# Layer-0 mixture: per-expert token-weight sums moved from the Vector engine to the Scalar engine, with new hand-offs for the buffers involved

A Trainium2 kernel in raw Bass, reviewed for correctness before it was run.

## The reference

~~~python
import numpy as np
import jax
import jax.numpy as jnp
def _softmax(x, axis=-1):
    return jax.nn.softmax(x, axis=axis)
def _gelu(x):
    return jax.nn.gelu(x, approximate=True)
def _silu(x):
    return jax.nn.silu(x)
def _sigmoid(x):
    return jax.nn.sigmoid(x)
def _layernorm(x, axis=-1, eps=1e-05):
    m = jnp.mean(x, axis=axis, keepdims=True)
    v = jnp.var(x, axis=axis, keepdims=True)
    return (x - m) / jnp.sqrt(v + eps)
def _scatter_add(tgt, idx, src, axis=0):
    return tgt.at[idx].add(src)
def _segment_sum(src, seg, n):
    return jax.ops.segment_sum(src, seg, n)
kernel_name = 'mk_seq_preln_d2_jaxref_r8_3889a9'
def setup_inputs(seed: int=0):
    np.random.seed(seed)
    _w = jnp.asarray
    def _L0_attn_setup():
        import jax, jax.numpy as jnp
        import numpy as np
        import math
        D_MODEL = 256
        NUM_HEAD = 16
        HEAD_DIM = D_MODEL // NUM_HEAD
        def _trunc_normal(key, shape, std):
            return jax.random.truncated_normal(key, -3.0, 3.0, shape, dtype=jnp.float32) * std
        key = jax.random.key(seed)
        kx, kp, ko = jax.random.split(key, 3)
        b, s = (4, 256)
        x = jax.random.normal(kx, (b, s, D_MODEL), dtype=jnp.float32)
        sigma_p = math.sqrt(2.0 / (D_MODEL + 3 * D_MODEL))
        w_project = _trunc_normal(kp, (3 * D_MODEL, D_MODEL), sigma_p)
        sigma_o = math.sqrt(2.0 / (D_MODEL + D_MODEL))
        w_out = _trunc_normal(ko, (D_MODEL, D_MODEL), sigma_o)
        return {'x': x, 'w_project': w_project, 'w_out': w_out}
    _L0_attn_in = _L0_attn_setup()
    def _L0_ffn_setup():
        import jax, jax.numpy as jnp
        import numpy as np
        TOP_K = 2
        key = jax.random.key(seed)
        k1, k2, k3, k4, k5 = jax.random.split(key, 5)
        B, S, H, O, E = (2, 128, 256, 256, 8)
        hidden_states = jax.random.normal(k1, (B, S, H), dtype=jnp.float32)
        router_w = jax.random.normal(k2, (O * E, H), dtype=jnp.float32) * 0.02
        router_b = jnp.zeros((O * E,), dtype=jnp.float32)
        expert_w = jax.random.normal(k3, (E, O, H), dtype=jnp.float32) * 0.02
        expert_b = jnp.zeros((E, O), dtype=jnp.float32)
        return {'hidden_states': hidden_states, 'router_w': router_w, 'router_b': router_b, 'expert_w': expert_w, 'expert_b': expert_b}
    _L0_ffn_in = _L0_ffn_setup()
    def _L1_attn_setup():
        import jax, jax.numpy as jnp
        import numpy as np
        NUM_HEADS = 16
        NUM_KV_HEADS = 4
        HEAD_DIM = 128
        HIDDEN = 256
        SEQ = 256
        BATCH = 2
        Q_PER_GROUP = NUM_HEADS // NUM_KV_HEADS
        GROUP_SIZE = (Q_PER_GROUP + 2) * HEAD_DIM
        TOTAL_PROJ = NUM_KV_HEADS * GROUP_SIZE
        key = jax.random.key(seed)
        k1, k2, k3 = jax.random.split(key, 3)
        x = jax.random.normal(k1, (SEQ, BATCH, HIDDEN), dtype=jnp.float32)
        w_qkv = jax.random.normal(k2, (TOTAL_PROJ, HIDDEN), dtype=jnp.float32) * 0.02
        w_proj = jax.random.normal(k3, (HIDDEN, NUM_HEADS * HEAD_DIM), dtype=jnp.float32) * 0.02
        return {'x': x, 'w_qkv': w_qkv, 'w_proj': w_proj}
    _L1_attn_in = _L1_attn_setup()
    def _L1_ffn_setup():
        import jax, jax.numpy as jnp
        import numpy as np
        BLOCK_SIZE = 32
        HIDDEN_SIZE = 256
        MLP_DIM = 2048
        NVFP4_LUT = jnp.array([0.0, 0.5, 1.0, 1.5, 2.0, 3.0, 4.0, 6.0, 0.0, -0.5, -1.0, -1.5, -2.0, -3.0, -4.0, -6.0], dtype=jnp.float32)
        def dequant_nvfp4(W_packed, scales, block=BLOCK_SIZE):
            N = W_packed.shape[0]
            low = W_packed & 15
            high = W_packed >> 4 & 15
            idx = jnp.stack([low, high], axis=-1).reshape(N, -1)
            vals = NVFP4_LUT[idx]
            K = vals.shape[1]
            vals = vals.reshape(N, K // block, block) * scales[:, :, None]
            return vals.reshape(N, K)
        key = jax.random.key(seed)
        ks = jax.random.split(key, 7)
        x = jax.random.normal(ks[0], (4, 32, HIDDEN_SIZE), dtype=jnp.float32)
        gate_W_packed = jax.random.randint(ks[1], (MLP_DIM, HIDDEN_SIZE // 2), 0, 32, dtype=jnp.int32)
        gate_scales = jax.random.uniform(ks[2], (MLP_DIM, HIDDEN_SIZE // BLOCK_SIZE), dtype=jnp.float32) * 0.1 + 0.001
        up_W_packed = jax.random.randint(ks[3], (MLP_DIM, HIDDEN_SIZE // 2), 0, 32, dtype=jnp.int32)
        up_scales = jax.random.uniform(ks[4], (MLP_DIM, HIDDEN_SIZE // BLOCK_SIZE), dtype=jnp.float32) * 0.1 + 0.001
        down_W_packed = jax.random.randint(ks[5], (HIDDEN_SIZE, MLP_DIM // 2), 0, 32, dtype=jnp.int32)
        down_scales = jax.random.uniform(ks[6], (HIDDEN_SIZE, MLP_DIM // BLOCK_SIZE), dtype=jnp.float32) * 0.1 + 0.001
        return {'x': x, 'gate_W_packed': gate_W_packed, 'gate_scales': gate_scales, 'up_W_packed': up_W_packed, 'up_scales': up_scales, 'down_W_packed': down_W_packed, 'down_scales': down_scales}
    _L1_ffn_in = _L1_ffn_setup()
    _d = {'L0_attn_x': _L0_attn_in['x'], 'L0_attn_w_project': _L0_attn_in['w_project'], 'L0_attn_w_out': _L0_attn_in['w_out'], 'L0_ffn_router_w': _L0_ffn_in['router_w'], 'L0_ffn_router_b': _L0_ffn_in['router_b'], 'L0_ffn_expert_w': _L0_ffn_in['expert_w'], 'L0_ffn_expert_b': _L0_ffn_in['expert_b'], 'L1_attn_w_qkv': _L1_attn_in['w_qkv'], 'L1_attn_w_proj': _L1_attn_in['w_proj'], 'L1_ffn_gate_W_packed': _L1_ffn_in['gate_W_packed'], 'L1_ffn_gate_scales': _L1_ffn_in['gate_scales'], 'L1_ffn_up_W_packed': _L1_ffn_in['up_W_packed'], 'L1_ffn_up_scales': _L1_ffn_in['up_scales'], 'L1_ffn_down_W_packed': _L1_ffn_in['down_W_packed'], 'L1_ffn_down_scales': _L1_ffn_in['down_scales']}
    _x0 = _d['L0_attn_x']
    _d['L0_attn_x'] = jax.random.normal(jax.random.fold_in(jax.random.key(seed), 1), (4, 512, 256), dtype=_x0.dtype)
    del _x0
    return _d
def reference(L0_attn_x, L0_attn_w_project, L0_attn_w_out, L0_ffn_router_w, L0_ffn_router_b, L0_ffn_expert_w, L0_ffn_expert_b, L1_attn_w_qkv, L1_attn_w_proj, L1_ffn_gate_W_packed, L1_ffn_gate_scales, L1_ffn_up_W_packed, L1_ffn_up_scales, L1_ffn_down_W_packed, L1_ffn_down_scales):
    def _L0_attn_ref(x, w_project, w_out):
        import jax, jax.numpy as jnp
        import numpy as np
        import math
        D_MODEL = 256
        NUM_HEAD = 16
        HEAD_DIM = D_MODEL // NUM_HEAD
        def _trunc_normal(key, shape, std):
            return jax.random.truncated_normal(key, -3.0, 3.0, shape, dtype=jnp.float32) * std
        b, s, d = x.shape
        qkv = jnp.einsum('bsd,od->bso', x, w_project)
        qkv = qkv.reshape(b, s, 3, NUM_HEAD, HEAD_DIM)
        qkv = jnp.transpose(qkv, (2, 0, 3, 1, 4))
        q, k, v = (qkv[0], qkv[1], qkv[2])
        att = jnp.einsum('bhqd,bhkd->bhqk', q, k) / math.sqrt(HEAD_DIM)
        causal = jnp.triu(jnp.ones((s, s), dtype=bool), k=1)
        att = jnp.where(causal[None, None, :, :], jnp.float32(-1000000000.0), att)
        att = jax.nn.softmax(att, axis=-1)
        out = jnp.einsum('bhqk,bhkd->bhqd', att, v)
        out = jnp.transpose(out, (0, 2, 1, 3)).reshape(b, s, d)
        return jnp.einsum('bsd,od->bso', out, w_out)
    def _L0_ffn_ref(hidden_states, router_w, router_b, expert_w, expert_b):
        import jax, jax.numpy as jnp
        import numpy as np
        TOP_K = 2
        B, S, H = hidden_states.shape
        E, O, _ = expert_w.shape
        T = B * S
        h = hidden_states.reshape(T, H)
        logits = (h @ router_w.T + router_b).reshape(T, O, E)
        probs = jax.nn.softmax(logits.astype(jnp.float32), axis=-1)
        w, sel = jax.lax.top_k(probs, TOP_K)
        w = w / jnp.sum(w, axis=-1, keepdims=True)
        w = w.astype(h.dtype)
        t_idx = jnp.arange(T)[:, None, None]
        c = jnp.zeros((T, E), dtype=h.dtype).at[t_idx, sel].add(w)
        expert_out = jnp.einsum('th,eoh->teo', h, expert_w) + expert_b[None, :, :]
        final = jnp.einsum('te,teo->to', c, expert_out)
        return final.reshape(B, S, O)
    def _L1_attn_ref(x, w_qkv, w_proj):
        import jax, jax.numpy as jnp
        import numpy as np
        NUM_HEADS = 16
        NUM_KV_HEADS = 4
        HEAD_DIM = 128
        HIDDEN = 256
        SEQ = 256
        BATCH = 2
        Q_PER_GROUP = NUM_HEADS // NUM_KV_HEADS
        GROUP_SIZE = (Q_PER_GROUP + 2) * HEAD_DIM
        TOTAL_PROJ = NUM_KV_HEADS * GROUP_SIZE
        s, b, _ = x.shape
        qkv = jnp.einsum('sbh,ph->sbp', x, w_qkv)
        qkv = qkv.reshape(s, b, NUM_KV_HEADS, GROUP_SIZE)
        q = qkv[..., :Q_PER_GROUP * HEAD_DIM].reshape(s, b, NUM_HEADS, HEAD_DIM)
        k = qkv[..., Q_PER_GROUP * HEAD_DIM:(Q_PER_GROUP + 1) * HEAD_DIM]
        v = qkv[..., (Q_PER_GROUP + 1) * HEAD_DIM:]
        q = q.transpose(1, 2, 0, 3)
        k = jnp.repeat(k.transpose(1, 2, 0, 3), Q_PER_GROUP, axis=1)
        v = jnp.repeat(v.transpose(1, 2, 0, 3), Q_PER_GROUP, axis=1)
        scale = 1.0 / jnp.sqrt(jnp.asarray(HEAD_DIM, dtype=x.dtype))
        scores = jnp.einsum('bhsd,bhtd->bhst', q, k) * scale
        attn = jax.nn.softmax(scores, axis=-1)
        out = jnp.einsum('bhst,bhtd->bhsd', attn, v)
        out = out.transpose(2, 0, 1, 3).reshape(s, b, NUM_HEADS * HEAD_DIM)
        return jnp.einsum('sbe,he->sbh', out, w_proj)
    def _L1_ffn_ref(x, gate_W_packed, gate_scales, up_W_packed, up_scales, down_W_packed, down_scales):
        import jax, jax.numpy as jnp
        import numpy as np
        BLOCK_SIZE = 32
        HIDDEN_SIZE = 256
        MLP_DIM = 2048
        NVFP4_LUT = jnp.array([0.0, 0.5, 1.0, 1.5, 2.0, 3.0, 4.0, 6.0, 0.0, -0.5, -1.0, -1.5, -2.0, -3.0, -4.0, -6.0], dtype=jnp.float32)
        def dequant_nvfp4(W_packed, scales, block=BLOCK_SIZE):
            N = W_packed.shape[0]
            low = W_packed & 15
            high = W_packed >> 4 & 15
            idx = jnp.stack([low, high], axis=-1).reshape(N, -1)
            vals = NVFP4_LUT[idx]
            K = vals.shape[1]
            vals = vals.reshape(N, K // block, block) * scales[:, :, None]
            return vals.reshape(N, K)
        B, S, H = x.shape
        xt = x.reshape(B * S, H)
        Wg = dequant_nvfp4(gate_W_packed, gate_scales)
        Wu = dequant_nvfp4(up_W_packed, up_scales)
        Wd = dequant_nvfp4(down_W_packed, down_scales)
        gate = jnp.einsum('th,nh->tn', xt, Wg)
        up = jnp.einsum('th,nh->tn', xt, Wu)
        gelu = jnp.tanh(0.7978845608028654 * (gate + 0.044715 * gate ** 3)) * gate * 0.5 + gate * 0.5
        inter = gelu * up
        out = jnp.einsum('tn,hn->th', inter, Wd)
        return out.reshape(B, S, H)
    x = L0_attn_x
    x = x + _L0_attn_ref(_layernorm(x, axis=-1), L0_attn_w_project, L0_attn_w_out)
    x = x + _L0_ffn_ref(_layernorm(x, axis=-1), L0_ffn_router_w, L0_ffn_router_b, L0_ffn_expert_w, L0_ffn_expert_b)
    x = x + _L1_attn_ref(_layernorm(x, axis=-1), L1_attn_w_qkv, L1_attn_w_proj)
    x = x + _L1_ffn_ref(_layernorm(x, axis=-1), L1_ffn_gate_W_packed, L1_ffn_gate_scales, L1_ffn_up_W_packed, L1_ffn_up_scales, L1_ffn_down_W_packed, L1_ffn_down_scales)
    return x
_drawn_inputs = setup_inputs
def setup_inputs(seed=0):
    import zlib
    import numpy as np
    out = dict(_drawn_inputs(seed))
    spreads = {'L0_ffn_router_b': (0.0, 0.1), 'L0_ffn_expert_b': (0.0, 0.1)}
    factors = {'L1_attn_w_qkv': 8.0, 'L1_attn_w_proj': 8.0}
    for name, (base, spread) in spreads.items():
        noise = np.random.default_rng([zlib.crc32(name.encode()), seed]).standard_normal(out[name].shape)
        drawn = base * np.exp(spread * noise) if base else spread * noise
        out[name] = jnp.asarray(drawn.astype(out[name].dtype))
    for name, factor in factors.items():
        out[name] = (out[name] * factor).astype(out[name].dtype)
    return out
~~~

## The kernel before

This version passed the check below.

Parts that the change does not touch are left out, as marked.

~~~python
from contextlib import ExitStack
from itertools import chain, islice
import numpy as np
import concourse.bass as bass
from concourse import mybir
F32 = mybir.dt.float32
F32R = mybir.dt.float32r
BF16 = mybir.dt.bfloat16
I32 = mybir.dt.int32
ALU = mybir.AluOpType
ACT = mybir.ActivationFunctionType
AX_X = mybir.AxisListType.X
P = 128
B = 4
S = 512
D = 256
KC = D // P
G = S // P
BANK = 512
EPS = 1e-5
class Store:
    def __init__(self, nc, stack):
        self.nc, self.stack = nc, stack
    def sb(self, name, shape, dt, side="left"):
        return self.stack.enter_context(self.nc.sbuf_tensor(name, shape, dt, side=side))
    def sem(self, name):
        return self.stack.enter_context(self.nc.semaphore(name))
# ... lines 28 to 46 left out
E = 8
EO = E * D
H1 = 16
KV = 4
HQ = H1 // KV
HD1 = 128
GROUP = (HQ + 2) * HD1
NW = KV * GROUP
FF = 2048
UC = 256
NC = FF // UC
DQ = 11
class Dequant:
# ... lines 60 to 76 left out
    def pieces(self, dve, n, parity, use, w_lo, w_hi):
# ... lines 78 to 87 left out
        return [made(k, ins) for k, ins in enumerate([
# ... lines 89 to 94 left out
            lambda: dve.scalar_tensor_tensor(mag, code, 6.0, mag, ALU.max, ALU.add),
            lambda: dve.scalar_tensor_tensor(mag, mag, -16.0, s, ALU.add, ALU.mult),
            lambda: dve.tensor_tensor(i32, i32, self.sign, ALU.bitwise_xor),
            lambda: dve.tensor_scalar(w_hi, mag, 0.5, None, ALU.mult),
            lambda: dve.scalar_tensor_tensor(w_lo, mag, 0.5, w_hi, ALU.mult, ALU.subtract),
        ])]
H0 = 16
HD0 = D // H0
HG = 4
NG = H0 // HG
HB = 32
STK = 4 * HD0
SHIFT = 96
NEG = -3.0e38
# ... lines 109 to 119 left out
PREPARE = [("xT", 0), ("xT", 1), ("qk", 0), ("qk", 1), ("qk", 2), ("qk", 3)]
START = PREPARE + max_work(0) + max_work(1)[:2] + [("turn", 0)] + max_work(1)[2:]
# ... lines 122 to 146 left out
def layer0_attention(nc, glob, A):
    X, ps, ident, identb = glob["X"], glob["ps"], glob["ident"], glob["identb"]
    passed_dve, passed_pool, passed_sp = glob["passed"]
    scratch_q, scratch_k = glob["scratch_q"], glob["scratch_k"]
    with ExitStack() as stack:
# ... lines 152 to 178 left out
        EQ = EO // B
# ... lines 180 to 186 left out
        NEXT = 9
        STACKED = 16 * 8
# ... lines 189 to 200 left out
        MAXB, STB, PVB, SELB = (0, 1), (2, 4), 6, 7
        BATCH_WORK = sum(map(len, bank_work(False, False)))
        def bank(n, width=BANK, off=0):
            return ps[:, n * BANK + off:n * BANK + off + width]
        ST_UNITS = [(0, (0, 1)), (0, (2, 3)), (1, (0, 1)), (1, (2, 3)), (2, (0, 1, 2, 3)), (3, (0, 1, 2, 3))]
# ... lines 206 to 215 left out
        LAST_WORK = len(START) - 2 + BATCH_WORK * (B - 1) + sum(map(len, bank_work(False, True)))
# ... lines 217 to 222 left out
        with nc.Block() as block:
# ... lines 224 to 291 left out
            def _(pool):
# ... lines 293 to 298 left out
                pool.wait_ge(const, 3)
                pool.affine_select(out=maskneg[:, :], in_=maskneg[:, :], compare_op=ALU.is_ge, fill=NEG, base=0,
                                   pattern=[[-1, P]], channel_multiplier=1).then_inc(const, 1)
                pool.affine_select(out=sel[:, :].rearrange("p (h r) -> p h r", r=HB),
# ... lines 303 to 305 left out
                def split_next(b):
                    def after(n, ins):
                        def piece():
                            if n is not None:
                                wait_alone(pool, s_next, NEXT * b + n, passed_pool)
                            ins().then_inc(s_next, 1)
                        return piece
                    r_hi, r_lo, e_hi, e_lo = (q[:, b] for q in quarters)
                    def first():
                        wait_alone(pool, load_next, 32 * b + 32, passed_pool)
                        pool.tensor_copy(r_hi, w_next[:, 0, :, :]).then_inc(s_next, 1)
                    def first_bias():
                        wait_alone(pool, load_b, 32 * b + 32, passed_pool)
                        if not (isinstance(b, int) and b == 0):
                            wait_alone(pool, s_b3, 96 * b, passed_pool)
                        pool.tensor_copy(b_part[:, 0, :], b_next[:, :]).then_inc(s_next, 1)
                    return [
                        first,
                        after(None, lambda: pool.tensor_copy(e_hi, w_next[:, 1, :, :])),
                        first_bias,
                        after(1, lambda: pool.tensor_tensor(r_lo, w_next[:, 0, :, :], r_hi.bitcast(F32), ALU.subtract)),
                        after(2, lambda: pool.tensor_tensor(e_lo, w_next[:, 1, :, :], e_hi, ALU.subtract)),
                        after(3, lambda: pool.tensor_tensor(b_next[:, :], b_next[:, :], b_part[:, 0, :], ALU.subtract)),
                        after(6, lambda: pool.tensor_copy(b_part[:, 1, :], b_next[:, :])),
                        after(7, lambda: pool.tensor_tensor(b_next[:, :], b_next[:, :], b_part[:, 1, :], ALU.subtract)),
                        after(8, lambda: pool.tensor_copy(b_part[:, 2, :], b_next[:, :])),
                    ]
                def root(b):
                    wait_alone(pool, s_mv, G * b + G, passed_pool)
                    pool.tensor_scalar(rstd[:, :], mv[:, :, 1], EPS, None, ALU.add).then_inc(s_rstd, 1)
                    wait_alone(pool, s_rstd, 2 * b + 1, passed_pool)
                    pool.tensor_tensor(rstd[:, :], rstd[:, :], half[:, :], ALU.pow).then_inc(s_rstd, 1)
                root(0)
# ... lines 339 to 344 left out
                def batch(b, first, last):
# ... lines 346 to 348 left out
                    for g in range(NG):
                        for u, (kt, heads) in enumerate(ST_UNITS):
                            wait_alone(pool, s_exp, 6 * (NG * b + g) + u + 1, passed_pool)
                            t = pt[kt][:, heads[0]:heads[-1] + 1, 0:P]
                            pool.affine_select(out=t, in_=t, compare_op=ALU.is_ge, fill=0.0, base=0,
                                               pattern=[[0, len(heads)], [1, P]],
                                               channel_multiplier=-1).then_inc(s_msk, 1)
# ... lines 356 to 478 left out
            def _(act):
                act.wait_ge(load, 16)
                act.activation(w_hi[:, :, :], w_f[:, :, :], ACT.Copy).then_inc(wsplit_hi, 1)
                act.wait_ge(const_v, 3)
                def take(b, n, parity, kind, arg):
                    if kind == "xT":
                        act.wait_ge(s_work, n + 1)
                        act.activation(xT_hi[:, arg, :], bank(MAXB[parity]), ACT.Copy).then_inc(s_xhi, 1)
                    if kind == "qk":
                        act.wait_ge(s_work, n + 1)
                        reach(act, s_scr, 64 * b)
                        act.activation(qk_hi[:, arg, :], bank(MAXB[parity]), ACT.Copy,
                                       scale=(HD0 ** -0.5 if arg < 2 else 1.0)).then_inc(s_qkhi, 1)
                for n, (kind, arg) in enumerate(START):
# ... lines 493 to 502 left out
                def batch(b, first, last):
                    for g, order, n, odd in schedule(b, first, last):
# ... lines 505 to 513 left out
                        reach(act, s_oT, t)
                        act.activation(o_raw[:, :], bank(PVB), ACT.Copy).then_inc(s_raw, 1)
                all_batches(act, batch)
            @block.vector
            def _(dve):
# ... lines 519 to 533 left out
                def normalised(b):
                    dve.wait_ge(s_rstd, 2 * b + 2)
                    for g in range(G):
                        dve.tensor_scalar(xn[:, g, :], X[:, b, g, :], mv[:, g, 0:1], rstd[:, g:g + 1],
                                          ALU.subtract, ALU.mult).then_inc(s_xn, 1)
                def take(b, n, parity, kind, arg, ahead, t_next=0):
                    src = bank(MAXB[parity])
# ... lines 541 to 543 left out
                    elif kind == "qk":
                        dve.wait_ge(s_qkhi, 4 * ahead + arg + 1)
                        reach(dve, s_scr, 64 * ahead)
                        ins = dve.scalar_tensor_tensor(qk_lo[:, arg, :], src, (HD0 ** -0.5 if arg < 2 else 1.0),
                                                       qk_hi[:, arg, :], ALU.mult, ALU.subtract)
                    elif kind == "v":
                        dve.wait_ge(s_work, n + 1)
                        ins = dve.tensor_copy(v[:, 2 * arg:2 * arg + 2, :, 0:HD0],
                                              src.rearrange("p (t h d) -> p t h d", t=2, d=HD0))
                    elif kind == "turn":
                        dve.wait_ge(s_work, n + 1)
                        reach(dve, s_shift, 32 * t_next)
                        dve.tensor_scalar(mt_hi[:, :], src[0:HG * G, 0:P], -1.0, None, ALU.mult).then_inc(s_mthi, 1)
                        dve.wait_ge(s_mthi, t_next + 1)
                        ins = dve.scalar_tensor_tensor(mt_lo[:, :], src[0:HG * G, 0:P], -1.0, mt_hi[:, :], ALU.mult,
                                                       ALU.subtract)
                    elif kind == "proj":
# ... lines 561 to 584 left out
                def normalise(t, g, q):
                    dve.wait_ge(s_den, t + 1)
                    dve.reciprocal(rec[:, P * q:P * (q + 1)], bank(SELB, P, P * q)).then_inc(s_rec, 1)
                    if q == G - 1:
                        dve.wait_ge(s_rec, G * (t + 1))
                        dve.tensor_tensor(oT[:, g, :], o_raw[:, :], rec[:, :], ALU.mult).then_inc(s_oT, 1)
                normalised(0)
                for n, (kind, arg) in enumerate(START):
# ... lines 593 to 611 left out
NU = EO // BANK
STEP = 1.5 * 2.0 ** -22
ZERO_STEP = 2.0 ** -100
# ... lines 615 to 619 left out
    wait_alone(pool, s_rstd, 2 * i + 1, passed)
    pool.tensor_tensor(rstd[:, :], rstd[:, :], half[:, :], ALU.pow).then_inc(s_rstd, 1)
def layer0_mixture(nc, glob, A):
    X, ps, ident = glob["X"], glob["ps"], glob["ident"]
    passed_dve, passed_pool, _ = glob["passed"]
    with ExitStack() as stack:
        st = Store(nc, stack)
        rw_hi, rw_lo, ew_hi, ew_lo = (glob[n] for n in ("rw_hi", "rw_lo", "ew_hi", "ew_lo"))
        b3 = glob["stage"][0:4, :, :]
        q_next = st.sb("q_next", [P, KC, NW // B], F32)
        p_next = st.sb("p_next", [P, H1 // B, D], F32)
        wq_q = [w[:, :, :].rearrange("p c (q n) -> p q c n", q=B) for w in (glob["wq_hi"], glob["wq_lo"])]
        wp_q = [w[:, :, :].rearrange("p (q h) n -> p q h n", q=B) for w in (glob["wp_hi"], glob["wp_lo"])]
        ones4 = st.sb("ones4", [4, P], BF16)
        ties = st.sb("ties", [P, E, P], BF16)
        mag = st.sb("mag_logits", [P, E, D], BF16)
        stats = st.sb("stats1", [P, 4, 6], F32)
        mv = st.sb("mv1", [P, 4, 2], F32)
        rstd = st.sb("rstd1", [P, 4], F32)
        half = st.sb("half1", [P, 4], F32)
        xn = st.sb("xn1", [P, 4, D], F32)
        xr_hi = st.sb("xr_hi", [P, KC, S], F32R)
        xr_lo = st.sb("xr_lo", [P, KC, S], F32R)
        xf = st.sb("xf", [P, KC, S], F32)
        xb_hi = [st.sb(f"xb_hi{n}", [P, KC, P], BF16) for n in range(2)]
        xb_lo = [st.sb(f"xb_lo{n}", [P, KC, P], BF16) for n in range(2)]
        lg = [st.sb(f"lg{n}", [P, E, D], F32) for n in range(2)]
        far, wt = st.sb("far", [P, E, D], F32), st.sb("wt", [P, E, D], F32)
        s4, h4 = st.sb("s4", [P, 4, D], F32), st.sb("h4", [P, 4, D], F32)
        h2, a2, c2 = (st.sb(n, [P, 2, D], F32) for n in ("h2", "a2", "c2"))
        m1, n1, c1, m2, both, mid = (st.sb(n, [P, D], F32) for n in ("m1", "n1", "c1", "m2", "both", "mid"))
        cw = [st.sb(f"cw{n}", [P, E], F32) for n in range(2)]
        load_next, s_next, const = st.sem("load_next1"), st.sem("next1"), st.sem("const1")
        NEXT = 2
        s_next_hi = st.sem("next1_hi")
        s_stat, s_mv, s_rstd = st.sem("stat1"), st.sem("mv1s"), st.sem("rstd1s")
        s_xn, s_tp, s_xhi, s_xlo = st.sem("xn1s"), st.sem("tp1"), st.sem("xhi1"), st.sem("xlo1")
        s_xbhi, s_xblo = st.sem("xb1hi"), st.sem("xb1lo")
        s_rt, s_lg, s_top = st.sem("router"), st.sem("logits"), st.sem("topk")
        s_mid, s_far, s_wt, s_cw = st.sem("from_middle"), st.sem("from_second"), st.sem("sigmoids"), st.sem("token_weights")
        s_c, s_u = st.sem("summed"), st.sem("experts")
        s_abs, s_pert = st.sem("magnitudes"), st.sem("ties_broken")
        TOP = 12
        def bank(n, width=BANK, off=0):
            return ps[:, n * BANK + off:n * BANK + off + width]
        def over_experts(a, experts=E):
            return a[:, :].rearrange("p (o n) -> p o n", o=1).to_broadcast([P, experts, D])
        def all_batches(eng, batch):
            batch(0, True, False)
            with eng.Fori(1, B - 1) as b:
                batch(b, False, False)
            batch(B - 1, False, True)
        def tiles(b, last):
            for t in range(4):
                yield t, 4 * b + t, ((b, t + 1) if t < 3 else None if last else (b + 1, 0))
        with nc.Block() as block:
            @block.sync
            def _(sp):
                def batch(b, first, last):
                    reach(sp, s_next, NEXT * b)
                    sp.dma_start(q_next[:, :, :], A["w_qkv"].rearrange("(c p) (q n) -> q p c n", p=P, q=B)[b]
                                 ).then_inc(load_next, 16)
                    sp.dma_start(p_next[:, :, :], A["w_proj"].rearrange("(q h p) n -> q p h n", p=P, q=B)[b]
                                 ).then_inc(load_next, 16)
                all_batches(sp, batch)
            @block.gpsimd
            def _(pool):
                pool.memset(half[:, :], -0.5).then_inc(const, 1)
                pool.memset(ones4[:, :], 1.0).then_inc(const, 1)
                for e in range(E):
                    pool.tensor_scalar(ties[:, e, :], glob["identb"][:, :], tie_break(e), None, ALU.mult).then_inc(const, 1)
                def split_next(b, k):
                    wait_alone(pool, s_next_hi, 2 * b + k + 1, passed_pool)
                    w, (hi, lo) = ((q_next, wq_q), (p_next, wp_q))[k]
                    pool.tensor_tensor(lo[:, b], w[:, :, :], hi[:, b], ALU.subtract).then_inc(s_next, 1)
                def tile_low(n, t):
                    wait_alone(pool, s_xbhi, n + 1, passed_pool)
                    pool.tensor_tensor(xb_lo[t % 2][:, :, :], xf[:, :, P * t:P * (t + 1)], xb_hi[t % 2][:, :, :],
                                       ALU.subtract).then_inc(s_xblo, 1)
                def from_middle(n, t):
                    wait_alone(pool, s_top, TOP * n + TOP, passed_pool)
                    if not isinstance(n, int) or n:
                        wait_alone(pool, s_cw, E * n, passed_pool)
                    pool.tensor_tensor(wt[:, :, :], lg[t % 2][:, :, :], over_experts(mid), ALU.subtract).then_inc(s_mid, 1)
                rstd_ops(pool, mv, rstd, half, s_mv, s_rstd, 0, passed_pool)
                tile_low(0, 0)
                from_middle(0, 0)
                def batch(b, first, last):
                    for t, n, after in tiles(b, last):
                        if t == 1 and not last:
                            rstd_ops(pool, mv, rstd, half, s_mv, s_rstd, b + 1, passed_pool)
                        if after:
                            tile_low(n + 1, after[1])
                            from_middle(n + 1, after[1])
                        if t % 2:
                            split_next(b, t // 2)
                all_batches(pool, batch)
            @block.tensor
            def _(pe):
                pe.wait_ge(const, 2 + E)
                def products(out, x_hi, x_lo, w_hi, w_lo, cols, bias):
                    pe.matmul(out, ones4[:, :], bias, start=True, stop=False)
                    for c in range(KC):
                        pe.matmul(out, x_hi(c), w_hi[:, c, cols], start=False, stop=False)
                        pe.matmul(out, x_hi(c), w_lo[:, c, cols], start=False, stop=False)
                        mm = pe.matmul(out, x_lo(c), w_hi[:, c, cols], start=False, stop=(c == KC - 1))
                    return mm
                def x_transposed(b):
                    pe.wait_ge(s_xn, 4 * b + 4)
                    reach(pe, s_lg, NU * 4 * b)
                    for c in range(KC):
                        for t in range(4):
                            tr = pe.transpose(bank(c, P, P * t), xn[:, t, P * c:P * (c + 1)], ident[:, :])
                        tr.then_inc(s_tp, 1)
                def router(b, n, t):
# ... lines 735 to 743 left out
                    for u in range(NU):
# ... lines 745 to 748 left out
                        mm.then_inc(s_pert, 1)
                def experts(n, t):
                    pe.wait_ge(s_xbhi, n + 1)
                    pe.wait_ge(s_xblo, n + 1)
                    for u in range(NU):
                        reach(pe, s_c, E * (n - 1) + 2 * (u + 1))
                        cols = slice(BANK * u, BANK * (u + 1))
                        products(bank(4 + u), lambda c: xb_hi[t % 2][:, c, :], lambda c: xb_lo[t % 2][:, c, :],
                                 ew_hi, ew_lo, cols, b3[:, 1, cols]).then_inc(s_u, 1)
                x_transposed(0)
                router(0, 0, 0)
                def batch(b, first, last):
                    for t, n, after in tiles(b, last):
                        if after:
                            router(after[0], n + 1, after[1])
                        if t == 2 and not last:
                            x_transposed(b + 1)
                        experts(n, t)
                all_batches(pe, batch)
            @block.scalar
            def _(act):
                def x_parts(b):
                    reach(act, s_xblo, 4 * b)
                    for c in range(KC):
                        act.wait_ge(s_tp, 2 * b + c + 1)
                        act.activation(xr_hi[:, c, :], bank(c), ACT.Copy).then_inc(s_xhi, 1)
                        act.activation(xf[:, c, :], bank(c), ACT.Copy).then_inc(s_xhi, 1)
                def tile_high(b, n, t):
                    act.wait_ge(s_xhi, 4 * b + 4)
                    reach(act, s_u, NU * (n - 1))
                    act.activation(xb_hi[t % 2][:, :, :], xf[:, :, P * t:P * (t + 1)], ACT.Copy).then_inc(s_xbhi, 1)
                def logits(n, t):
                    for u in range(NU):
                        act.wait_ge(s_rt, NU * n + u + 1)
                        act.activation(mag[:, 2 * u:2 * u + 2, :], bank(u).rearrange("p (e o) -> p e o", e=2),
                                       ACT.Abs).then_inc(s_abs, 1)
                    for u in range(NU):
                        act.wait_ge(s_pert, NU * n + u + 1)
                        if u == 0:
                            reach(act, s_mid, n - 1)
                            reach(act, s_far, n - 1)
                        act.activation(lg[t % 2][:, 2 * u:2 * u + 2, :],
                                       bank(u).rearrange("p (e o) -> p e o", e=2), ACT.Copy).then_inc(s_lg, 1)
                def sigmoids(n):
                    act.wait_ge(s_mid, n + 1)
                    act.activation(wt[:, :, :], wt[:, :, :], ACT.Sigmoid, scale=2.0).then_inc(s_wt, 1)
                x_parts(0)
                tile_high(0, 0, 0)
                logits(0, 0)
                sigmoids(0)
                def batch(b, first, last):
                    for t, n, after in tiles(b, last):
                        if after:
                            tile_high(after[0], n + 1, after[1])
                            logits(n + 1, after[1])
                        if t == 2 and not last:
                            x_parts(b + 1)
                        if after:
                            sigmoids(n + 1)
                        if t == 0:
                            act.wait_ge(load_next, 32 * b + 32)
                            act.activation(wq_q[0][:, b], q_next[:, :, :], ACT.Copy).then_inc(s_next_hi, 1)
                            act.activation(wp_q[0][:, b], p_next[:, :, :], ACT.Copy).then_inc(s_next_hi, 1)
                all_batches(act, batch)
            @block.vector
            def _(dve):
                dve.wait_ge(const, 2)
                def statistics(b):
                    for j in range(4):
                        dve.bn_stats(stats[:, j, :], X[:, b, j, :]).then_inc(s_stat, 1)
                    for j in range(4):
                        wait_alone(dve, s_stat, 4 * b + j + 1, passed_dve)
                        dve.bn_aggr(mv[:, j, :], stats[:, j, :]).then_inc(s_mv, 1)
                def normalised(b):
                    dve.wait_ge(s_rstd, 2 * b + 2)
                    for j in range(4):
                        dve.tensor_scalar(xn[:, j, :], X[:, b, j, :], mv[:, j, 0:1], rstd[:, j:j + 1],
                                          ALU.subtract, ALU.mult).then_inc(s_xn, 1)
                def x_low(b):
                    for c in range(KC):
                        dve.wait_ge(s_xhi, 4 * b + 2 * c + 2)
                        dve.tensor_tensor(xr_lo[:, c, :], xf[:, c, :], xr_hi[:, c, :].bitcast(F32), ALU.subtract).then_inc(s_xlo, 1)
                class Steps:
                    def __init__(self, sem, start):
                        self.sem, self.start, self.done = sem, start, 0
                    def free(self, ins):
                        self.done += 1
                        ins.then_inc(self.sem, 1)
                    def step(self, ins):
                        self.free(ins)
                        dve.wait_ge(self.sem, self.start + self.done)
                def two_greatest(n, t):
                    L = lg[t % 2]
                    do = Steps(s_top, TOP * n)
                    dve.wait_ge(s_lg, NU * n + NU)
                    do.free(dve.tensor_tensor(h4[:, :, :], L[:, 0:4, :], L[:, 4:8, :], ALU.max))
                    do.step(dve.tensor_tensor(s4[:, :, :], L[:, 0:4, :], L[:, 4:8, :], ALU.min))
                    do.free(dve.tensor_tensor(h2[:, :, :], h4[:, 0:2, :], h4[:, 2:4, :], ALU.max))
                    do.free(dve.tensor_tensor(c2[:, :, :], s4[:, 0:2, :], s4[:, 2:4, :], ALU.max))
                    do.step(dve.tensor_tensor(a2[:, :, :], h4[:, 0:2, :], h4[:, 2:4, :], ALU.min))
                    do.free(dve.tensor_tensor(a2[:, :, :], a2[:, :, :], c2[:, :, :], ALU.max))
                    do.free(dve.tensor_tensor(m1[:, :], h2[:, 0, :], h2[:, 1, :], ALU.max))
                    do.step(dve.tensor_tensor(n1[:, :], h2[:, 0, :], h2[:, 1, :], ALU.min))
                    do.step(dve.tensor_tensor(c1[:, :], a2[:, 0, :], a2[:, 1, :], ALU.max))
                    do.step(dve.tensor_tensor(m2[:, :], n1[:, :], c1[:, :], ALU.max))
                    do.step(dve.tensor_tensor(both[:, :], m1[:, :], m2[:, :], ALU.add))
                    if not isinstance(n, int) or n:
                        dve.wait_ge(s_mid, n)
                    do.free(dve.tensor_scalar(mid[:, :], both[:, :], 0.5, None, ALU.mult))
                    assert do.done == TOP
                def from_second(n, t):
                    dve.tensor_tensor(far[:, :, :], lg[t % 2][:, :, :], over_experts(m2), ALU.subtract).then_inc(s_far, 1)
                def token_weights(n, t):
                    dve.wait_ge(s_far, n + 1)
                    dve.wait_ge(s_wt, n + 1)
                    for e in range(E):
                        dve.scalar_tensor_tensor(wt[:, e, :], far[:, e, :], 0.0, wt[:, e, :], ALU.is_ge, ALU.mult,
                                                 accum_out=cw[t % 2][:, e:e + 1]).then_inc(s_cw, 1)
                def weigh(b, n, t):
                    c_t = cw[t % 2]
                    dve.wait_ge(s_cw, E * n + E)
                    x = X[:, b, t, :]
                    for u in range(NU):
                        dve.wait_ge(s_u, NU * n + u + 1)
                        for e in (0, 1):
                            dve.scalar_tensor_tensor(x, bank(4 + u, D, D * e), c_t[:, 2 * u + e:2 * u + e + 1], x,
                                                     ALU.mult, ALU.add).then_inc(s_c, 1)
                            dve.wait_ge(s_c, E * n + 2 * u + e + 1)
                statistics(0)
                normalised(0)
                x_low(0)
                two_greatest(0, 0)
                from_second(0, 0)
                token_weights(0, 0)
                def batch(b, first, last):
                    for t, n, after in tiles(b, last):
                        if t == 1 and not last:
                            statistics(b + 1)
                        if t == 2 and not last:
                            normalised(b + 1)
                        if after:
                            two_greatest(n + 1, after[1])
                        if t == 2 and not last:
                            x_low(b + 1)
                        weigh(b, n, t)
                        if after:
                            from_second(n + 1, after[1])
                            token_weights(n + 1, after[1])
                all_batches(dve, batch)
T8 = 32
OC = 4
NB = S // P
SCALE1 = HD1 ** -0.5
def layer1_attention(nc, glob, A):
    X, ps, ident = glob["X"], glob["ps"], glob["ident"]
    passed_dve, passed_pool, passed_sp = glob["passed"]
    with ExitStack() as stack:
        st = Store(nc, stack)
# ... lines 907 to 926 left out
        UNITS = [(name, k) for k in range(NC // G) for name in ("gate", "up")]
# ... lines 928 to 944 left out
        NM = KV * (HQ + 1)
        SMA, SMB = 4, 7
        TURNED, MASKED, MAXED, SHIFTED = 1, 2, 3, SMA
# ... lines 948 to 956 left out
        QK = NM // NB
        with nc.Block() as block:
# ... lines 959 to 968 left out
            def _(pool):
                pool.memset(half[:, :], -0.5).then_inc(const, 1)
                pool.memset(mask[:, :], -1.0e30).then_inc(const, 1)
                for m in range(P // 8):
                    pool.wait_ge(const, 2 + m)
                    mk = mask[:, :].rearrange("p (b q) -> p b q", q=8)
                    pool.affine_select(out=mk, in_=mk, compare_op=ALU.not_equal, fill=0.0, base=-8 * m,
                                       pattern=[[0, 4], [-1, 8]], channel_multiplier=1).then_inc(const, 1)
                rstd_ops(pool, mv, rstd, half, s_mv, s_rstd, 0, passed_pool)
                with pool.Fori(1, G) as g:
                    rstd_ops(pool, mv, rstd, half, s_mv, s_rstd, g, passed_pool)
            @block.tensor
            def _(pe):
# ... lines 982 to 1065 left out
            def _(act):
                def x_high(g):
                    for c in range(KC):
                        act.wait_ge(s_tp, 2 * g + c + 1)
                        act.activation(xT_hi[:, c, :].rearrange("p (o b q) -> p b o q", b=B, q=8),
                                       bank(4 + c).rearrange("p (b o q) -> p b o q", b=B, q=8),
                                       ACT.Copy).then_inc(s_xhi, 1)
                def queries_keys_high(g, tiles):
                    for m in tiles:
                        act.wait_ge(s_qk, NM * g + m + 1)
                        act.activation(qk_hi[:, m // (HQ + 1), m % (HQ + 1), :], bank(m % 2),
                                       ACT.Copy).then_inc(s_qkhi, 1)
                def value_rows(g):
                    for j in range(NB):
                        act.wait_ge(s_v, NB * g + j + 1)
                        act.activation(v[:, j, :, :], bank(4 + j).rearrange("p (k n) -> p k n", k=KV),
                                       ACT.Copy).then_inc(s_vev, 1)
                def exponentials(g, j):
                    n = NB * g + j
                    act.wait_ge(s_sma, SMA * n + SHIFTED)
                    act.activation(sc[j % 2][:, :, :], sc[j % 2][:, :, :], ACT.Exp, scale=SCALE1).then_inc(s_ex, 1)
                def outputs_hi(g, j, kv_heads):
                    n = NB * g + j
                    for k in kv_heads:
                        act.wait_ge(s_pv, KV * n + k + 1)
                        act.activation(o_tile(oT_hi, j, k), bank(4 + k).rearrange("p (n q) -> p n q", q=T8),
                                       ACT.Copy).then_inc(s_ohi, 1)
                x_high(0)
                queries_keys_high(0, range(NM))
# ... lines 1095 to 1108 left out
            def _(dve):
# ... lines 1110 to 1128 left out
                def softmax_b(g, j):
# ... lines 1130 to 1137 left out
                    dve.tensor_tensor(s[:, :, :], s[:, :, :],
                                      z[:, :].rearrange("p (h o) -> p h o", o=1).to_broadcast([P, H1, T8]),
                                      ALU.mult).then_inc(s_smb, 1)
                    yield
                    dve.wait_ge(s_smb, SMB * n + 3)
# ... lines 1143 to 1168 left out
                def normalised(g):
                    dve.wait_ge(s_rstd, 2 * g + 2)
                    for b in range(B):
                        dve.tensor_scalar(xn[:, b, :], X[:, b, g, :], mv[:, b, 0:1], rstd[:, b:b + 1],
                                          ALU.subtract, ALU.mult).then_inc(s_xn, 1)
                def x_low(g):
                    for c in range(KC):
# ... lines 1176 to 1213 left out
MT = FF // P
GELU_C = 0.7978845608028654
GELU_A = 0.044715
def layer1_mlp(nc, glob, A):
    X, ps, ident = glob["X"], glob["ps"], glob["ident"]
    passed_dve, passed_pool, passed_sp = glob["passed"]
    with ExitStack() as stack:
        st = Store(nc, stack)
# ... lines 1222 to 1244 left out
        PAIR = [m % 3 for m in range(MT - 2)] + [0, 2]
        XPAIR = PAIR[MT - 3]
# ... lines 1247 to 1251 left out
        with nc.Block() as block:
# ... lines 1253 to 1257 left out
            def _(pool):
                pool.memset(half[:, :], -0.5).then_inc(const, 1)
                rstd_ops(pool, mv, rstd, half, s_mv, s_rstd, 0, passed_pool)
                with pool.Fori(1, B) as b:
                    rstd_ops(pool, mv, rstd, half, s_mv, s_rstd, b, passed_pool)
            @block.tensor
            def _(pe):
# ... lines 1265 to 1317 left out
            def _(act):
                def x_high(b):
                    for c in range(2):
                        act.wait_ge(s_tp, 2 * b + c + 1)
                        act.activation(xT_hi[:, c, :], bank(2 * XPAIR + c), ACT.Copy).then_inc(s_xhi, 1)
                def square(n, m):
                    act.wait_ge(s_gu, 2 * n + 2)
# ... lines 1325 to 1330 left out
                def high(n, m):
                    act.wait_ge(s_it, n + 1)
                    reach(act, s_dn, n - 1)
                    act.activation(it_hi[m % 2][:, :], it[m % 2][:, :], ACT.Copy).then_inc(s_ihi, 1)
                x_high(0)
                def batch(b, first, last):
# ... lines 1337 to 1347 left out
            def _(dve):
# ... lines 1349 to 1354 left out
                def normalised(b):
                    dve.wait_ge(s_rstd, 2 * b + 2)
                    for t in range(4):
                        dve.tensor_scalar(xn[:, t, :], X[:, b, t, :], mv[:, t, 0:1], rstd[:, t:t + 1],
                                          ALU.subtract, ALU.mult).then_inc(s_xn, 1)
                def x_low(b):
                    for c in range(2):
                        dve.wait_ge(s_xhi, 2 * b + c + 1)
                        dve.tensor_tensor(xT_lo[:, c, :], bank(2 * XPAIR + c), xT_hi[:, c, :], ALU.subtract).then_inc(s_xlo, 1)
                def inner(n, m):
                    dve.wait_ge(s_sq, n + 1)
                    dve.scalar_tensor_tensor(g2[m % 2][:, :], g2[m % 2][:, :], 1.0, bank(2 * PAIR[m]),
                                             ALU.add, ALU.mult).then_inc(s_in, 1)
                def inter(n, m):
                    dve.wait_ge(s_th, n + 1)
                    dve.scalar_tensor_tensor(th[m % 2][:, :], th[m % 2][:, :], 1.0, bank(2 * PAIR[m]),
                                             ALU.add, ALU.mult).then_inc(s_gate, 1)
                    dve.wait_ge(s_gate, n + 1)
                    dve.scalar_tensor_tensor(it[m % 2][:, :], th[m % 2][:, :], 0.5, bank(2 * PAIR[m] + 1),
                                             ALU.mult, ALU.mult).then_inc(s_it, 1)
                def low(n, m):
                    dve.wait_ge(s_ihi, n + 1)
# ... lines 1377 to 1411 left out
def build(nc, A, out, phases=(1, 2, 3, 4)):
    with ExitStack() as stack:
        st = Store(nc, stack)
        X = st.sb("X", [P, B, G, D], F32)
        ident = st.sb("ident", [P, P], F32)
        identb = st.sb("identb", [P, P], BF16)
        ps = stack.enter_context(nc.psum_tensor("ps", [P, 8 * BANK], F32))
# ... lines 1419 to 1421 left out
        glob = {
# ... lines 1423 to 1427 left out
            "scratch_q": nc.dram_tensor("scratch_q", [2, D, S], BF16, kind="Internal").ap(),
            "scratch_k": nc.dram_tensor("scratch_k", [2, D, S], BF16, kind="Internal").ap(),
# ... lines 1430 to 1460 left out
def layouts(L0_attn_x, L0_attn_w_project, L0_attn_w_out, L0_ffn_router_w, L0_ffn_router_b, L0_ffn_expert_w,
            L0_ffn_expert_b, L1_attn_w_qkv, L1_attn_w_proj, L1_ffn_gate_W_packed, L1_ffn_gate_scales,
            L1_ffn_up_W_packed, L1_ffn_up_scales, L1_ffn_down_W_packed, L1_ffn_down_scales):
    E, O = L0_ffn_expert_b.shape
# ... lines 1465 to 1484 left out
def kernel(**inputs):
# ... lines 1486 to 1489 left out
    A = {name: nc.dram_tensor(f"in_{name}", a.shape, mybir.dt.from_np(a.dtype), kind="ExternalInput").ap()
         for name, a in arrays.items()}
    out = nc.dram_tensor("out", arrays["x"].shape, F32, kind="ExternalOutput").ap()
# ... lines 1493 to 1496 left out
~~~

## The change

The change shortens the Vector engine's work per tile in the expert mixture. The mask-and-multiply over all eight experts becomes one instruction that writes its result over `far`. The Scalar engine then sums each expert's row with a Copy activation and `accum_out` into `cw`. A new semaphore `s_kept` hands the masked weights to the Scalar engine and frees `wt` for the Pool engine, and `s_cw` now reports the finished sums back to the Vector engine.

~~~diff
--- before.py
+++ after.py
@@ -648,17 +648,18 @@
         s4, h4 = st.sb("s4", [P, 4, D], F32), st.sb("h4", [P, 4, D], F32)
         h2, a2, c2 = (st.sb(n, [P, 2, D], F32) for n in ("h2", "a2", "c2"))
         m1, n1, c1, m2, both, mid = (st.sb(n, [P, D], F32) for n in ("m1", "n1", "c1", "m2", "both", "mid"))
         cw = [st.sb(f"cw{n}", [P, E], F32) for n in range(2)]
+        summed = st.sb("summed_away", [P, D], BF16)
         load_next, s_next, const = st.sem("load_next1"), st.sem("next1"), st.sem("const1")
         NEXT = 2
         s_next_hi = st.sem("next1_hi")
         s_stat, s_mv, s_rstd = st.sem("stat1"), st.sem("mv1s"), st.sem("rstd1s")
         s_xn, s_tp, s_xhi, s_xlo = st.sem("xn1s"), st.sem("tp1"), st.sem("xhi1"), st.sem("xlo1")
         s_xbhi, s_xblo = st.sem("xb1hi"), st.sem("xb1lo")
         s_rt, s_lg, s_top = st.sem("router"), st.sem("logits"), st.sem("topk")
         s_mid, s_far, s_wt, s_cw = st.sem("from_middle"), st.sem("from_second"), st.sem("sigmoids"), st.sem("token_weights")
-        s_c, s_u = st.sem("summed"), st.sem("experts")
+        s_kept, s_c, s_u = st.sem("kept"), st.sem("summed"), st.sem("experts")
         s_abs, s_pert = st.sem("magnitudes"), st.sem("ties_broken")
         TOP = 12
         def bank(n, width=BANK, off=0):
             return ps[:, n * BANK + off:n * BANK + off + width]
@@ -698,9 +699,9 @@
                                        ALU.subtract).then_inc(s_xblo, 1)
                 def from_middle(n, t):
                     wait_alone(pool, s_top, TOP * n + TOP, passed_pool)
                     if not isinstance(n, int) or n:
-                        wait_alone(pool, s_cw, E * n, passed_pool)
+                        wait_alone(pool, s_kept, n, passed_pool)
                     pool.tensor_tensor(wt[:, :, :], lg[t % 2][:, :, :], over_experts(mid), ALU.subtract).then_inc(s_mid, 1)
                 rstd_ops(pool, mv, rstd, half, s_mv, s_rstd, 0, passed_pool)
                 tile_low(0, 0)
                 from_middle(0, 0)
@@ -791,12 +792,18 @@
                                        bank(u).rearrange("p (e o) -> p e o", e=2), ACT.Copy).then_inc(s_lg, 1)
                 def sigmoids(n):
                     act.wait_ge(s_mid, n + 1)
                     act.activation(wt[:, :, :], wt[:, :, :], ACT.Sigmoid, scale=2.0).then_inc(s_wt, 1)
+                def token_weights(n, t):
+                    act.wait_ge(s_kept, n + 1)
+                    for e in range(E):
+                        act.activation(summed[:, :], far[:, e, :], ACT.Copy, accum_out=cw[t % 2][:, e:e + 1]
+                                       ).then_inc(s_cw, 1)
                 x_parts(0)
                 tile_high(0, 0, 0)
                 logits(0, 0)
                 sigmoids(0)
+                token_weights(0, 0)
                 def batch(b, first, last):
                     for t, n, after in tiles(b, last):
                         if after:
                             tile_high(after[0], n + 1, after[1])
@@ -804,8 +811,9 @@
                         if t == 2 and not last:
                             x_parts(b + 1)
                         if after:
                             sigmoids(n + 1)
+                            token_weights(n + 1, after[1])
                         if t == 0:
                             act.wait_ge(load_next, 32 * b + 32)
                             act.activation(wq_q[0][:, b], q_next[:, :, :], ACT.Copy).then_inc(s_next_hi, 1)
                             act.activation(wp_q[0][:, b], p_next[:, :, :], ACT.Copy).then_inc(s_next_hi, 1)
@@ -856,15 +864,15 @@
                         dve.wait_ge(s_mid, n)
                     do.free(dve.tensor_scalar(mid[:, :], both[:, :], 0.5, None, ALU.mult))
                     assert do.done == TOP
                 def from_second(n, t):
+                    reach(dve, s_cw, E * n)
                     dve.tensor_tensor(far[:, :, :], lg[t % 2][:, :, :], over_experts(m2), ALU.subtract).then_inc(s_far, 1)
                 def token_weights(n, t):
                     dve.wait_ge(s_far, n + 1)
                     dve.wait_ge(s_wt, n + 1)
-                    for e in range(E):
-                        dve.scalar_tensor_tensor(wt[:, e, :], far[:, e, :], 0.0, wt[:, e, :], ALU.is_ge, ALU.mult,
-                                                 accum_out=cw[t % 2][:, e:e + 1]).then_inc(s_cw, 1)
+                    dve.scalar_tensor_tensor(far[:, :, :], far[:, :, :], 0.0, wt[:, :, :], ALU.is_ge, ALU.mult
+                                             ).then_inc(s_kept, 1)
                 def weigh(b, n, t):
                     c_t = cw[t % 2]
                     dve.wait_ge(s_cw, E * n + E)
                     x = X[:, b, t, :]
~~~

## The check

The check is the build for the chip, then a run in the instruction-level simulator with its race detector on. The run must end, and the outputs must be finite and agree with the reference within bounds. The ways it can end:

A. it passes
B. a data race: two accesses to the same memory (SBUF, PSUM or DRAM) that nothing orders, a PSUM bank conflict among them
C. a semaphore race: a wait that different increments can meet, or an increment or clear that is not ordered with a wait and can change what the wait sees
D. deadlock or hang: instructions wait on each other for ever, whether the build finds the cycle, the simulator stops, or the run times out
E. NaN or inf turns up in an output or on the way
F. wrong values: finite, but they differ from the reference by more than the check allows
G. a read of memory that was never written or still holds another tile's data, or an access out of bounds
H. the build refuses the kernel: no space, an operand or instruction that the hardware rules do not allow, or a check of the builder such as low-precision accumulation
I. the chip stops the program with an error

## The review, before the run

Indices: n runs over 0..15 (n = 4b + t), E = 8, NU = 4. `s_kept` gains 1 per tile from the Vector engine. `s_cw` gains 8 per tile, now only from the Scalar engine.

**`far`.** The writers are `from_second(n)` and the in-place `far = (far >= 0) * wt`; the new reader is the Scalar engine.
- The in-place step waits for `s_far` n+1 and `s_wt` n+1.
- The Scalar engine waits with `act.wait_ge(s_kept, n + 1)`.
- The next overwrite is guarded by `reach(dve, s_cw, E * n)`, meaning every sum of tiles 0..n-1 is done. `weigh(n-1)` has already waited for the same value. For n = 0 the target is 0; `reach` already takes zero and negative targets elsewhere, as in `NU * (n - 1)`.

**`wt`.** Pool writes it, the Scalar engine applies the sigmoid in place, and the Vector engine only reads it now. Pool's `wait_alone(pool, s_kept, n, passed_pool)` means tile n-1 has been consumed. That consumption followed `s_wt`, so the sigmoid is covered too. The n = 0 skip is unchanged.

**`cw[t % 2]`.** It now crosses engines and has only two buffers.
- The read in `weigh(n)` waits for `s_cw` 8n+8.
- The Scalar engine rewrites the same buffer at tile n+2, after `s_kept` n+3. The Vector engine issues that increment after `weigh(n+1)`, hence after `weigh(n)`, and each step of `weigh` ends in a wait on `s_c`. The reuse is ordered.
- Parity agrees: `token_weights(n + 1, after[1])` writes with the same t that `weigh` later uses.

**Deadlock.** In iteration n the Scalar engine now stops until the Vector engine finishes `weigh(n)`, `from_second(n+1)` and `token_weights(n+1)`.
- `weigh(n)` needs `s_cw` 8n+8, supplied one iteration earlier or in the prologue.
- It also needs `experts(n)`, whose `xb_hi` and `xb_lo` come from the previous iteration.
- PE runs `router(n+1)` first, which needs the Abs and logit copies. `logits(n+1)` precedes the new wait.
- At t = 2, `x_parts(b + 1)` also precedes it, so `x_low(b + 1)`, which the Vector engine runs before `weigh`, can proceed.
- At t = 0 the `q_next` and `p_next` copies come after the new wait. Pool needs them only in `split_next` at t = 1 and t = 3, so no cycle forms.
- In the prologue, Vector runs `from_second(0, 0)` and `token_weights(0, 0)` without needing any sum.
- In the last tile `after` is None on both engines, and `weigh(15)` needs 128 increments: 16 × 8.

**Semaphore values.** Each semaphore has one incrementing engine, and the targets are exact. Vector cannot raise `s_kept` past n+1 before the Scalar engine has passed its wait, because `weigh(n)` needs the sums.

**`summed`: the least trusted place.** Eight activations in a row write the whole of `summed[:, :]` with no wait between them.
- Nothing reads it, so only write-after-write on one engine is in question.
- The Trainium skill's PSUM page describes the ScalarE queue as strict FIFO. Its VectorE page documents the same-engine hazard as read-after-write, which does not occur here.
- A detector that demanded a semaphore for every same-engine overlap would report this in the first tile.
- Between tiles the chain `s_cw` → Vector → `s_kept` orders the writes.

**Numerics.** The mask and product are unchanged and stay fp32 in `far`. The output `summed` is bf16 but `cw` is F32. The Trainium skill's ScalarE activation tables page says the accumulator adds the fp32 results, so the bf16 rounding touches only the discarded copy. Each `accum_out` fills its own column. The order of a 256-term fp32 sum does not matter at this scale.

**Build.** `[P, 8, 256]` operands start on partition 0, so both inputs share a quadrant. `summed` adds 512 bytes per partition. Rough addition of the visible buffers, with guesses for the hidden globals, gives about 200 KiB against about 208 KiB usable: tight, but likely to fit. One more semaphore is harmless.

Chances: A 0.70, B 0.15, C 0.01, D 0.02, E 0.01, F 0.04, G 0.01, H 0.05, I 0.01.

Forecast: A

## The result

The version failed with a data race.

~~~text
RaceCondition: Single-core race (core 0)
WRITE(summed_away) without proper synchronization with prior op WRITE(summed_away) which is Activation instruction #152, but this WRITE is only synchronized with Activation instructions through #151.
Prior Instruction I-5140 : ACT Activation wait:S[kept]>=1 out=[dt.bfloat16@summed_away_set:[[256, 128], [1, 256]], dt.float32@cw0_set:[[8, 128], [1, 1]]] in=[dt.float32@far_set:[[2048, 128], [1, 256]], 0, 1, 0] func=ActivationFunctionType.Copy  update:S[token_weights]++1
Current Instruction I-5141 : ACT Activation out=[dt.bfloat16@summed_away_set:[[256, 128], [1, 256]], dt.float32@cw0_set+1:[[8, 128], [1, 1]]] in=[dt.float32@far_set+256:[[2048, 128], [1, 256]], 0, 1, 0] func=ActivationFunctionType.Copy  update:S[token_weights]++1
~~~

## The repair

A later version passed the same check. Against the failing version:

~~~diff
--- before.py
+++ after.py
@@ -643,19 +643,18 @@
         xf = st.sb("xf", [P, KC, S], F32)
         xb_hi = [st.sb(f"xb_hi{n}", [P, KC, P], BF16) for n in range(2)]
         xb_lo = [st.sb(f"xb_lo{n}", [P, KC, P], BF16) for n in range(2)]
         lg = [st.sb(f"lg{n}", [P, E, D], F32) for n in range(2)]
         far, wt = st.sb("far", [P, E, D], F32), st.sb("wt", [P, E, D], F32)
         s4, h4 = st.sb("s4", [P, 4, D], F32), st.sb("h4", [P, 4, D], F32)
         h2, a2, c2 = (st.sb(n, [P, 2, D], F32) for n in ("h2", "a2", "c2"))
         m1, n1, c1, m2, both, mid = (st.sb(n, [P, D], F32) for n in ("m1", "n1", "c1", "m2", "both", "mid"))
         cw = [st.sb(f"cw{n}", [P, E], F32) for n in range(2)]
-        summed = st.sb("summed_away", [P, D], BF16)
         load_next, s_next, const = st.sem("load_next1"), st.sem("next1"), st.sem("const1")
         NEXT = 2
         s_next_hi = st.sem("next1_hi")
         s_stat, s_mv, s_rstd = st.sem("stat1"), st.sem("mv1s"), st.sem("rstd1s")
         s_xn, s_tp, s_xhi, s_xlo = st.sem("xn1s"), st.sem("tp1"), st.sem("xhi1"), st.sem("xlo1")
         s_xbhi, s_xblo = st.sem("xb1hi"), st.sem("xb1lo")
         s_rt, s_lg, s_top = st.sem("router"), st.sem("logits"), st.sem("topk")
         s_mid, s_far, s_wt, s_cw = st.sem("from_middle"), st.sem("from_second"), st.sem("sigmoids"), st.sem("token_weights")
         s_kept, s_c, s_u = st.sem("kept"), st.sem("summed"), st.sem("experts")
@@ -790,19 +789,19 @@
                             reach(act, s_far, n - 1)
                         act.activation(lg[t % 2][:, 2 * u:2 * u + 2, :],
                                        bank(u).rearrange("p (e o) -> p e o", e=2), ACT.Copy).then_inc(s_lg, 1)
                 def sigmoids(n):
                     act.wait_ge(s_mid, n + 1)
                     act.activation(wt[:, :, :], wt[:, :, :], ACT.Sigmoid, scale=2.0).then_inc(s_wt, 1)
                 def token_weights(n, t):
                     act.wait_ge(s_kept, n + 1)
                     for e in range(E):
-                        act.activation(summed[:, :], far[:, e, :], ACT.Copy, accum_out=cw[t % 2][:, e:e + 1]
+                        act.activation(far[:, e, :], far[:, e, :], ACT.Copy, accum_out=cw[t % 2][:, e:e + 1]
                                        ).then_inc(s_cw, 1)
                 x_parts(0)
                 tile_high(0, 0, 0)
                 logits(0, 0)
                 sigmoids(0)
                 token_weights(0, 0)
                 def batch(b, first, last):
                     for t, n, after in tiles(b, last):
                         if after:
~~~

## Which parts matter

Each of these was run through the same check:

- only the part of the repair at lines 799 to 799 (from `act.activation(summed[:, :], far[:, e, :], ACT.Copy, accum_out=cw[t % `) of the failing version: passed the check

## Why

The fault is in the new Scalar-engine loop:

`act.activation(summed[:, :], far[:, e, :], ACT.Copy, accum_out=cw[t % 2][:, e:e + 1]`

All eight trips over `e` write the same bytes, the whole of `summed[:, :]`. The only wait is `act.wait_ge(s_kept, n + 1)`, before the loop. Each activation increments `s_cw`, but the Scalar engine never waits on `s_cw`. Within one call, nothing therefore tells the detector that one write to `summed` has finished when the next begins.

The tool's two instructions can be placed from their operands. The prior one waits for `S[kept]>=1`, so n + 1 = 1 and n = 0. It reads `far_set` at offset 0 and writes `cw0_set` at offset 0, so it is e = 0 of `token_weights(0, 0)`. The current one reads `far_set+256` and writes `cw0_set+1`, so it is e = 1 of the same call. It carries no wait at all.

The phrase "only synchronized with Activation instructions through #151" fits the existing chain. In code order the Scalar engine runs `sigmoids(0)` just before `token_weights(0, 0)`. The sigmoid increments `s_wt`, the Vector engine waits with `dve.wait_ge(s_wt, n + 1)` and then raises `s_kept`, and the Scalar engine waits for that. This proves the sigmoid finished, which fits #151. The e = 0 activation is #152, and nothing between it and the e = 1 activation proves that it finished. The conflict is write after write on one engine.

By the same code, each call holds seven adjacent pairs of this kind. The tool reports the first pair of the first call.

The older Vector loop had no such conflict, because each trip wrote its own slice `wt[:, e, :]` and its own column of `cw`.

The repair replaces the output by `far[:, e, :]`. Each trip's main output is now the slice it reads, so no two of the eight share output bytes, and the `cw` columns were already separate. This cures the fault: the overlapping access no longer exists. The in-place Copy is fp32 to fp32, and nothing needs the slice after its sum. The next tile's write of `far` is already held by `reach(dve, s_cw, E * n)`.

The run of parts decides which lines matter: the output change at line 799 alone passed. Deleting `summed = st.sb("summed_away", [P, D], BF16)` has nothing to do with the race; it removes a buffer that is no longer used. The same run shows that the rest of the change passes this check: the `s_kept` hand-off, the two-buffer reuse of `cw`, and the space taken while `summed` was still allocated.

Another cure would be a wait on `s_cw` between trips, `act.wait_ge(s_cw, E * n + e)` for e > 0, at the price of serialising the activations (not run).

The evidence does not settle whether writes from consecutive activations ever land out of order on hardware.

## On a chip

Probably no wrong result on a chip: nothing in the code reads `summed`, so the order in which its bytes land changes no output, and the sums go to separate columns of `cw`. This rests on the code. The Trainium skill's "ScalarE: Activation LUTs" says back-to-back activations overlap by about 93 ns, so the detector's point is real in principle, but nothing shown measures such write-after-write pairs.

## The review in hindsight

The review found the exact place, called `summed` the least trusted, and described the eight unwaited writes. It even wrote that a detector demanding a semaphore for every same-engine overlap "would report this in the first tile". It then forecast A and gave B 0.15.

The step that went wrong was closing the doubt with "the ScalarE queue as strict FIFO" and with the documented hazard being read-after-write. That treats the order in which instructions start as the order in which their writes finish. It also answers what the silicon might do, while the check asks what the race detector can prove. That nothing reads `summed` rightly left only write-after-write in question, but two unordered writes are enough for the report.

The code hinted at the stricter rule. Engines wait on their own increments elsewhere: `dve.wait_ge(s_c, E * n + 2 * u + e + 1)` in `weigh`, and `pool.wait_ge(const, 2 + m)` before each `affine_select` on `mask`. Those cases also read what was written, so they are not proof. But the replaced loop, which had no waits, gave each trip its own output slice. Tracing what the Scalar engine had last been told about its own work, the sigmoid by way of `s_wt` and `s_kept`, would have shown e = 0 uncovered when e = 1 writes.

Its analysis of the other hand-offs held up in the run of line 799 alone.

## What to carry to other kernels

When a loop sends unwanted output to a shared scratch buffer, treat that buffer like any other: to pass this check, consecutive writes from the Scalar engine need a wait or an explicit drain between them that covers the earlier write's completion, or separate bytes, even if nobody reads the result. An increment on each instruction does not order the same engine's later accesses until that engine, directly or through another engine, waits on it. When an accumulator output is all that is wanted, writing the main output over the instruction's own input slice can avoid both the extra buffer and the overlap, as the repaired version did here; check that the slices of different trips are disjoint, that nothing needs the old input afterwards, and that the next writer of the buffer waits for the sums.
